# A change to a kernel

A Trainium2 kernel in Tile for eight cores. Each change is traced through the code before it is run; then its result is given, and at the end why.

## The inputs

From the reference program:

~~~python
kernel_name = 'mk_vit_tower_postln_d1_tok_img768_r4_d61e68'
~~~

The reference program's inputs, by name, type and shape, before any split over the cores:

~~~text
x: bfloat16 [64, 224, 224, 3]
L0_tok_W: bfloat16 [192, 768]
L0_tok_b: bfloat16 [192]
L0_tok_cls_token: bfloat16 [1, 1, 192]
L0_tok_pos_embed: bfloat16 [1, 197, 192]
L0_attn_w_in: bfloat16 [768, 192]
L0_attn_w_conv: bfloat16 [384, 1, 4]
L0_attn_w_xproj: bfloat16 [33, 384]
L0_attn_w_dt: bfloat16 [384, 1]
L0_attn_b_dt: bfloat16 [384]
L0_attn_a_log: bfloat16 [384, 16]
L0_attn_d_param: bfloat16 [384]
L0_attn_w_out: bfloat16 [192, 384]
L0_ffn_W_qkv: bfloat16 [576, 192]
L0_ffn_b_qkv: bfloat16 [576]
L0_ffn_W_gate: bfloat16 [8, 192]
L0_ffn_b_gate: bfloat16 [8]
L0_ffn_A: bfloat16 [8, 16, 192]
L0_ffn_B_lora: bfloat16 [8, 576, 16]
L0_ffn_W_proj: bfloat16 [192, 192]
L0_ffn_b_proj: bfloat16 [192]
~~~

## The kernel

This version passes the check below. Parts that the changes do not touch are left out, as marked.

~~~python
from concourse import mybir
BF = mybir.dt.bfloat16
F32 = mybir.dt.float32
F16 = mybir.dt.float16
F32R = mybir.dt.float32r
AL = mybir.AluOpType
AF = mybir.ActivationFunctionType
AX = mybir.AxisListType
NIMG = 8
T = 197
TP = 198
KA, KB = 116, 82
SHIFT = 24.0
QS = (0, 98)
KW = (98, 99)
def input_shard_spec():
    return {"x": (("core_a", "core_b", "hbm"), None, None, None)}
def kernel(tc, ins, outs):
    nc = tc.nc
    out = outs[0]
    mm, tr = nc.tensor.matmul, nc.tensor.transpose
    V, S, G = nc.vector, nc.scalar, nc.gpsimd
    from contextlib import ExitStack
    with ExitStack() as st:
        cp = st.enter_context(tc.sbuf_pool(name="cp", bufs=1))
        wk = st.enter_context(tc.sbuf_pool(name="wk", bufs=2))
        w4 = st.enter_context(tc.sbuf_pool(name="w4", bufs=4))
        pu = st.enter_context(tc.psum_pool(name="pu", bufs=2))
        py = st.enter_context(tc.psum_pool(name="py", bufs=1))
# ... lines 30 to 32 left out
        def psf(p, n):
            t = pm.tile([128, 512], F32, name="mm", tag="mm")
            return t[:p, :n]
        def psb(p, n):
            t = pm.tile([128, 1024], BF, name="mb", tag="mm")
            return t[:p, :n]
        def psh(p, n):
            t = pm.tile([128, 1024], F16, name="mh", tag="mm")
            return t[:p, :n]
        x = ins["x"]
        xts = {}
        def load_x(b):
            for h in range(2):
                t = wk.tile([98, 768], BF, name="xt", tag="xt", bufs=4)
                src = x[b, h * 112:(h + 1) * 112, :, :].rearrange("(i r) (j w) c -> i j r (w c)", r=16, w=16)
                for i in range(7):
                    nc.sync.dma_start(out=t[i * 14:(i + 1) * 14, :].rearrange("p (r q) -> p r q", r=16), in_=src[i])
                xts[b, h] = t
        wtok = ld.tile([96, 2, 768], BF, name="wtok")
        nc.sync.dma_start(out=wtok[:], in_=ins["L0_tok_W"].rearrange("(m p) k -> p m k", p=96))
        load_x(0)
        pos = ld.tile([99, 2, 192], BF, name="pos")
        for h in range(2):
            nc.gpsimd.dma_start(out=pos[:, h, :], in_=ins["L0_tok_pos_embed"][0, QS[h]:QS[h] + 99, :])
        tokb = ld.tile([96, 2], BF, name="tokb")
        nc.gpsimd.dma_start(out=tokb[:], in_=ins["L0_tok_b"].rearrange("(m p) -> p m", p=96))
        clsT = ld.tile([96, 2], BF, name="clsT")
        nc.gpsimd.dma_start(out=clsT[:], in_=ins["L0_tok_cls_token"][0, 0, :].rearrange("(m p) -> p m", p=96))
        win = ld.tile([128, 6, 192], BF, name="win")
        nc.sync.dma_start(out=win[:], in_=ins["L0_attn_w_in"].rearrange("(j p) k -> p j k", p=128))
        wcv = ld.tile([128, 3, 4], BF, name="wcv")
        nc.sync.dma_start(out=wcv[:], in_=ins["L0_attn_w_conv"].rearrange("(j p) o k -> p j (o k)", p=128))
        wxp = ld.tile([33, 384], BF, name="wxp")
        nc.sync.dma_start(out=wxp[:], in_=ins["L0_attn_w_xproj"][:, :])
        wdtb = ld.tile([128, 3], BF, name="wdtb")
        nc.sync.dma_start(out=wdtb[:], in_=ins["L0_attn_w_dt"].rearrange("(j p) o -> p (j o)", p=128))
        bdt = cp.tile([128, 3], BF, name="bdt")
        nc.sync.dma_start(out=bdt[:], in_=ins["L0_attn_b_dt"].rearrange("(j p) -> p j", p=128))
        alog = ld.tile([128, 3, 16], BF, name="alog")
        nc.sync.dma_start(out=alog[:], in_=ins["L0_attn_a_log"].rearrange("(j p) n -> p j n", p=128))
        dpar = ld.tile([128, 3], BF, name="dpar")
        nc.sync.dma_start(out=dpar[:], in_=ins["L0_attn_d_param"].rearrange("(j p) -> p j", p=128))
        load_x(1)
        wout = ld.tile([96, 2, 384], BF, name="wout")
        nc.sync.dma_start(out=wout[:], in_=ins["L0_attn_w_out"].rearrange("(m p) k -> p m k", p=96))
        wqkv = ld.tile([96, 6, 192], BF, name="wqkv")
        nc.sync.dma_start(out=wqkv[:], in_=ins["L0_ffn_W_qkv"].rearrange("(m p) k -> p m k", p=96))
        wg = ld.tile([8, 192], BF, name="wg")
        nc.sync.dma_start(out=wg[:], in_=ins["L0_ffn_W_gate"][:, :])
        la = ld.tile([128, 192], BF, name="la")
        nc.sync.dma_start(out=la[:], in_=ins["L0_ffn_A"].rearrange("n r d -> (n r) d"))
        lb = ld.tile([96, 6, 8, 16], BF, name="lb")
        for j in range(6):
            nc.sync.dma_start(out=lb[:, j], in_=ins["L0_ffn_B_lora"][:, j * 96:(j + 1) * 96, :].rearrange("n p r -> p n r"))
        wpj = ld.tile([96, 2, 192], BF, name="wpj")
        nc.sync.dma_start(out=wpj[:], in_=ins["L0_ffn_W_proj"].rearrange("(m p) k -> p m k", p=96))
        ones = ld.tile([128, 128], BF, name="ones")
        V.memset(ones[:], 1.0)
        ident = cp.tile([128, 128], BF, name="ident")
        G.affine_select(out=ident[:], in_=ones[:], pattern=[[-1, 128]], compare_op=AL.is_equal, fill=0.0, base=0, channel_multiplier=1)
        identf = cp.tile([128, 128], F32, name="identf")
        V.tensor_copy(identf[:], ident[:])
        identh = cp.tile([128, 128], F16, name="identh")
        V.tensor_copy(identh[:], ident[:])
        identr = cp.tile([128, 128], F32R, name="identr")
        V.tensor_copy(identr[:], ident[:])
        identc = cp.tile([128, 96], BF, name="identc")
        V.memset(identc[96:128], 0.0)
        V.tensor_copy(identc[:96], ident[:96, :96])
        mhalf = cp.tile([128, 2], F32, name="mhalf")
        V.memset(mhalf[:], -0.5)
        sht = cp.tile([128, 1], F32, name="sht")
        V.memset(sht[:], -SHIFT)
        wtr = ld.tile([96, 2, 768], BF, name="wtr")
# ... lines 107 to 109 left out
        wtT = cp.tile([128, 6, 192], BF, name="wtT")
# ... lines 111 to 117 left out
        posT = cp.tile([96, 2, T], F32, name="posT")
        ps = psb(96, 400).rearrange("p (m t) -> p m t", m=2)
# ... lines 120 to 122 left out
        tokbf = cp.tile([96, 2], F32, name="tokbf")
# ... lines 124 to 127 left out
        wcvf = ld.tile([128, 3, 4], F32, name="wcvf")
        V.tensor_copy(wcvf[:], wcv[:])
        dgC = cp.tile([128, 3, 4, 128], F32R, name="dgC")
# ... lines 131 to 133 left out
        wiT = cp.tile([128, 2, 768], BF, name="wiT")
# ... lines 135 to 141 left out
        wdt = cp.tile([128, 3], F32, name="wdt")
        V.tensor_copy(wdt[:], wdtb[:])
        onesh = cp.tile([33, 128], F16, name="onesh")
        V.memset(onesh[:], 1.0)
        wxf = cp.tile([128, 3, 80], F32R, name="wxf")
        V.tensor_scalar(wxf[:], ones[:, 0:80].unsqueeze(1).to_broadcast([128, 3, 80]), 0.0, None, op0=AL.mult)
        ps = psb(128, 108).rearrange("p (j k) -> p j k", j=3)
# ... lines 149 to 153 left out
        amat = cp.tile([128, 3, 16], F32, name="amat")
        S.activation(amat[:], alog[:], AF.Exp)
        V.tensor_scalar(amat[:], amat[:], -1.0, None, op0=AL.mult)
        dparf = cp.tile([128, 3], F32, name="dparf")
        V.tensor_copy(dparf[:], dpar[:])
        dgD = cp.tile([128, 3, 128], F32R, name="dgD")
        for j in range(3):
            V.tensor_scalar(dgD[:, j, :], ident[:], dparf[:, j:j + 1], None, op0=AL.mult)
        xT = [cp.tile([128, 6, 2, T], BF, name=f"xT{p}") for p in range(1)]
        ab = [cp.tile([128, 2, 4, TP], F32, name=f"ab{p}") for p in range(3)]
        h1T = [cp.tile([128, 2, T], F16, name=f"h1T{p}") for p in range(3)]
# ... lines 165 to 171 left out
        hhs = [cp.tile([128, 2, 2, TP], BF, name=f"hh{p}") for p in range(3)]
        hls = [cp.tile([128, 2, 2, TP], BF, name=f"hl{p}") for p in range(3)]
# ... lines 174 to 176 left out
        x0r = [cp.tile([128, 2, 4 + TP], F32R, name=f"x0r{p}") for p in range(2)]
        for t in x0r:
            V.tensor_scalar(t[:, :, 0:4], ones[:, 0:8].rearrange("p (a b) -> p a b", a=2), 0.0, None, op0=AL.mult)
        Mp = [[cp.tile([128, 16, k], F16, name=f"M{p}{k}") for k in (KA, KB)] for p in range(4)]
        dTp = [cp.tile([128, 4, 384], F16, name=f"dT{p}") for p in range(2)]
# ... lines 182 to 186 left out
        W = {}
        def late_setup():
            woT = cp.tile([128, 3, 192], F32R, name="woT")
# ... lines 190 to 196 left out
            wq = cp.tile([128, 2, 2, 12, 32], BF, name="wq")
            wv = cp.tile([128, 2, 12, 17], BF, name="wv")
# ... lines 199 to 201 left out
            blq = cp.tile([128, 2, 12, 32], BF, name="blq")
            blv = cp.tile([128, 12, 17], BF, name="blv")
# ... lines 204 to 228 left out
            wga = cp.tile([128, 2, 136], BF, name="wga")
# ... lines 230 to 232 left out
            for m in range(2):
                tr(ps[:, m, 0:8], wg[:, m * 96:(m + 1) * 96], ident[:8, :8])
                tr(ps[:, m, 8:136], la[:, m * 96:(m + 1) * 96], ident[:])
            S.copy(wga[:96], ps)
            yield
            wpT = cp.tile([96, 2, 192], BF, name="wpT")
            ps = psb(96, 384).rearrange("p (m k) -> p m k", m=2)
            for m in range(2):
                for j in range(2):
                    tr(ps[:, m, j * 96:(j + 1) * 96], wpj[:, j, m * 96:(m + 1) * 96], ident[:96, :96])
            S.copy(wpT[:], ps)
            rI = cp.tile([128, 192], BF, name="rI")
            G.memset(rI[96:128], 0.0)
            G.memset(rI[:96, 0:96], 0.0)
            G.tensor_copy(rI[:96, 96:192], ident[:96, :96])
            nc.sync.dma_start(out=rI[96:97, :], in_=ins["L0_ffn_b_proj"].rearrange("(o n) -> o n", o=1))
            W.update(wq=wq, wv=wv, blq=blq, blv=blv, wga=wga, wpT=wpT, rI=rI)
            yield
        def fl(ap):
            return ap.rearrange("p b t -> p (b t)")
        def front(p, r):
            halves = [(bb, h) for bb in range(2) for h in range(2)]
            pend = None
            for bb, h in halves:
                xt = xts[2 * p + bb, h]
                if pend is not None:
                    pend()
                ps = psb(128, 588).rearrange("p (k t) -> p k t", k=6)
                for k in range(6):
                    tr(ps[:, k, :], xt[:, k * 128:(k + 1) * 128], ident[:98, :98])
                dst = xT[0][:, :, bb, 1 + h * 98:1 + h * 98 + 98]
                pend = (lambda d=dst, q=ps: S.copy(d, q))
                yield
            pend()
            if p < 3:
                load_x(2 * p + 2)
                load_x(2 * p + 3)
            yield
            hh, hl = hhs[p % 3], hls[p % 3]
            r.update(hh=hh, hl=hl)
            def embed(m):
                ps = psf(96, 394)
                for k in range(6):
                    mm(ps, wtT[:, k, m * 96:(m + 1) * 96], xT[0][:, k].rearrange("p b t -> p (b t)"), start=(k == 0), stop=(k == 5))
                return ps
            def hadd(m, ps):
                hf = wk.tile([96, 2, T], F32, name="hf", tag="th", bufs=2)
                V.tensor_tensor(hf[:], ps.rearrange("p (b t) -> p b t", b=2), posT[:, m:m + 1, :].to_broadcast([96, 2, T]), op=AL.add)
                return hf
            def hsplit(m, hf):
                S.copy(hh[:96, m, :, 0:T], hf[:])
                G.tensor_tensor(hl[:96, m, :, 0:T], hf[:], hh[:96, m, :, 0:T], op=AL.subtract)
            e0 = embed(0)
            yield
            f0 = hadd(0, e0)
            e1 = embed(1)
            yield
            hsplit(0, f0)
            f1 = hadd(1, e1)
            yield
            hsplit(1, f1)
            yield
            yield from mamba_in(p, r)
        def inproj(r, c):
            ps = psf(128, 2 * TP)
            i = 0
            for m in range(2):
                for t in (r["hh"], r["hl"]):
                    mm(ps, wiT[:, m, c * 128:(c + 1) * 128], fl(t[:, m]), start=(i == 0), stop=(i == 3))
                    i += 1
            return ps
        def silu(dst, ps):
            th = wk.tile([128, 2 * TP], F32, name="th", tag="th", bufs=2)
            S.activation(th[:], ps, AF.Tanh)
            V.scalar_tensor_tensor(dst, th[:], 1.0, ps, op0=AL.add, op1=AL.mult)
        def zgate(r):
            r["zs"] = [None] * 3
            for j in range(3):
                ps = inproj(r, 3 + j)
                yield
                zs = wk.tile([128, 2, TP], F32, name="zs", tag="zs", bufs=3)
                silu(fl(zs[:]), ps)
                r["zs"][j] = zs
                yield
        def mamba_in(p, r):
            xs = [wk.tile([128, 2, TP], F32R, name="xs", tag="xs", bufs=5) for _ in range(3)]
            x0 = [None] * 3
            def split(j, ps):
                x0[j] = x0r[j % 2]
                S.copy(x0[j][:, :, 4:], ps.rearrange("p (b t) -> p b t", b=2))
            def conv(j):
                ps = psf(128, 2 * TP)
                for k in range(4):
                    mm(ps, dgC[:, j, k, :], x0[j][:, :, 1 + k:1 + k + TP], start=(k == 0), stop=(k == 3))
                return ps
            i0 = inproj(r, 0)
            yield
            split(0, i0)
            i1 = inproj(r, 1)
            yield
            split(1, i1)
            c0 = conv(0)
            yield
            silu(fl(xs[0][:]), c0)
            i2 = inproj(r, 2)
            yield
            split(2, i2)
            c1 = conv(1)
            yield
            silu(fl(xs[1][:]), c1)
            c2 = conv(2)
            yield
            silu(fl(xs[2][:]), c2)
            yield
            ps = psf(80, 2 * TP)
            for j in range(3):
                mm(ps, wxf[:, j, :], fl(xs[j][:]), start=(j == 0), stop=(j == 2))
            yield
            pj = wk.tile([80, 2, TP], F16, name="pj", tag="pj")
            S.copy(fl(pj[:]), ps)
            scr = nc.dram_tensor(f"cscr{p}", [2, 16, TP], F16)
            nc.sync.dma_start(out=scr[:, :, :].rearrange("b n t -> n b t"), in_=pj[64:80])
            cbcs = []
            for bb in range(2):
                cbc = wk.tile([128, 16, TP], F16, name="cbc", tag="cbc", bufs=4)
                nc.sync.dma_start(out=cbc[:].rearrange("p n t -> p (n t)"),
                                  in_=scr[bb:bb + 1].rearrange("o n t -> o (n t)").to_broadcast([128, 16 * TP]))
                cbcs.append(cbc)
            yield
            bps = psh(KA, 64).rearrange("p (i b n) -> p i b n", n=16, b=2)
            bT = wk.tile([KA, 2, 2, 16], F16, name="bT", tag="bT")
            for bb in range(2):
                tr(bps[:, 0, bb, :], pj[0:16, bb, 0:KA], identh[:16, :16])
                tr(bps[:KB, 1, bb, :], pj[0:16, bb, KA:TP], identh[:16, :16])
            yield
            V.tensor_copy(bT[:, 0], bps[:, 0])
            V.tensor_copy(bT[:KB, 1], bps[:KB, 1])
            dt = [wk.tile([128, 2, TP], F32, name="dt", tag="dt", bufs=4) for _ in range(3)]
            dtx = wk.tile([128, 3, 2, TP], F16, name="dtx", tag="dtx", bufs=1)
            ps = psf(128, 2 * TP)
            mm(ps, onesh[32:33, :], fl(pj[32:33]), start=True, stop=True)
            yield
            for j in range(3):
                S.activation(fl(dt[j][:]), ps, AF.Softplus, scale=wdt[:, j:j + 1], bias=bdt[:, j:j + 1])
            yield
            Ms = []
            def mk(bb, i):
                if i == 0:
                    Ms.append([])
                k = (KA, KB)[i]
                Mt = Mp[(2 * p + bb) % 4][i]
                G.affine_select(out=Mt[:k], in_=bT[:k, i, bb].unsqueeze(2).to_broadcast([k, 16, k]),
                                pattern=[[0, 16], [-1, k]], compare_op=AL.is_equal, fill=0.0, base=0, channel_multiplier=1)
                Ms[bb].append(Mt)
            V.tensor_tensor(fl(dtx[:, 0]), fl(dt[0][:]), fl(xs[0][:]), op=AL.mult)
            mk(0, 0)
            yield
            V.tensor_tensor(fl(dtx[:, 1]), fl(dt[1][:]), fl(xs[1][:]), op=AL.mult)
            V.tensor_tensor(fl(dtx[:, 2]), fl(dt[2][:]), fl(xs[2][:]), op=AL.mult)
            yield
            dT = dTp[p % 2]
            pend = None
            for bb in range(2):
                for i, (o, k) in enumerate(((0, KA), (KA, KB))):
                    if pend:
                        pend()
                    ps = psh(k, 384)
                    for j in range(3):
                        tr(ps[:, j * 128:(j + 1) * 128], dtx[:, j, bb, o:o + k], identh[:])
                    pend = (lambda d=dT[:k, 2 * bb + i, :], q=ps: S.copy(d, q))
                    if (bb, i) != (0, 0):
                        mk(bb, i)
                    yield
            pend()
            r.update(xs=xs, cbc=cbcs, M=Ms, dt=dt, dT=dT)
            yield
        def dec(g):
            p, q = divmod(g, 24)
            j, q = divmod(q, 8)
            return p, j, q // 2, q % 2
        ub, hb, gb, yb = {}, {}, {}, {}
        def emit_exp(k, half):
            p, j, nq, _ = dec(2 * k)
            a = ab[k % 3]
            for n in (2 * half, 2 * half + 1):
                S.activation(a[:, :, n, 1:], res[p]["dt"][j][:, :, 1:], AF.Exp, scale=amat[:, j, 4 * nq + n:4 * nq + n + 1])
        def emit_u(g):
            p, j, nq, bb = dec(g)
            r = res[p]
            u = pu.tile([128, 1024], F32, name="u")
            MA, MB = r["M"][bb]
            la_ = r["dT"][:, bb * 2, j * 128:(j + 1) * 128]
            lb_ = r["dT"][:, bb * 2 + 1, j * 128:(j + 1) * 128]
            n0 = nq * 4
            uv = u[:, 0:4 * TP].rearrange("p (s t) -> p s t", t=TP)
            mm(uv[:, 0:3, 0:KA], la_, MA[:, n0:n0 + 3, :], start=True, stop=True)
            mm(uv[:, 3, 0:KA], la_, MA[:, n0 + 3, :], start=True, stop=True)
            mm(uv[:, 0:2, KA:], lb_, MB[:, n0:n0 + 2, :], start=True, stop=True)
            mm(uv[:, 2:4, KA:], lb_, MB[:, n0 + 2:n0 + 4, :], start=True, stop=True)
            ub[g] = u
        def emit_scan(g):
            p, j, nq, bb = dec(g)
            H = w4.tile([128, 4, TP], F32R, name="H", bufs=4)
            a = ab[(g // 2) % 3]
            V.tensor_tensor_scan(H[:].rearrange("p s t -> p (s t)"), a[:, bb].rearrange("p s t -> p (s t)"),
                                 ub.pop(g)[:, 0:4 * TP], 0.0, op0=AL.mult, op1=AL.add)
            hb[g] = H
        def emit_mult(g):
            p, j, nq, bb = dec(g)
            H = hb[g]
            G.tensor_tensor(H[:], H[:], res[p]["cbc"][bb][:, 4 * nq:4 * nq + 4, :], op=AL.mult)
        def emit_y(g):
            p, j, nq, bb = dec(g)
            H = hb.pop(g)
            if nq == 0 and bb == 0:
                yps = py.tile([128, 512], F32, name="yps")
                mm(yps[:, :2 * TP], dgD[:, j, :], fl(res[p]["xs"][j][:]), start=True, stop=False)
                yb[0] = yps
            yps = yb[0]
            for s in range(4):
                mm(yps[:, bb * TP:(bb + 1) * TP], identr[:], H[:, s, :], start=False, stop=(nq == 3 and s == 3 and bb == 1))
        def emit_yz(g):
            p, j, nq, bb = dec(g)
            if nq == 3 and bb == 1:
                if j == 0:
                    res[p]["yz"] = wk.tile([128, 3, 2, TP], F32R, name="yz", tag="yz", bufs=1)
                V.tensor_tensor(fl(res[p]["yz"][:, j]), yb[0][:, :2 * TP], fl(res[p]["zs"][j][:]), op=AL.mult)
        def lnorm(ps, dst, box):
            hs = at.tile([99, 2, 192], F32, name="hs", tag="hs")
            dst = hs if dst is None else dst
            box.append(hs)
            S.copy(hs[:], ps)
            stt = w4.tile([99, 2, 6], F32, name="stt")
            mv = w4.tile([99, 2, 2], F32, name="mv")
            rs = w4.tile([99, 2], F32, name="rs")
            for h in range(2):
                V.bn_stats(stt[:, h, :], hs[:, h, :])
                V.bn_aggr(mv[:, h, :], stt[:, h, :])
            yield
            G.tensor_scalar(rs[:], mv[:, :, 1], 1e-5, None, op0=AL.add)
            G.tensor_tensor(rs[:], rs[:], mhalf[:99], op=AL.pow)
            yield
            for h in range(2):
                V.tensor_scalar(dst[:, h, :], hs[:, h, :], mv[:, h, 0:1], rs[:, h:h + 1], op0=AL.subtract, op1=AL.mult)
            yield
        def transp(src, dt_, idn):
            t = pm.tile([128, 512 if dt_ == F32 else 1024], dt_, name="mt", tag="mm")
            ps = t[:96, :400].rearrange("p (m t) -> p m t", m=2)
            for m in range(2):
                for h in range(2):
                    tr(ps[:, m, QS[h]:QS[h] + KW[h]], src[:KW[h], h, m * 96:(m + 1) * 96], idn[:KW[h], :KW[h]])
            return ps[:, :, :T]
        lock = [False]
        def attn(p, bb):
            r = res[p]
            b = 2 * p + bb
            for _ in range(3 * bb):
                yield
            yz = r["yz"]
            mine = at.tile([99, 2, 192], BF, name="mine", tag="mine")
            ps = psf(99, 384).rearrange("p (h e) -> p h e", h=2)
            for h in range(2):
                for j in range(3):
                    mm(ps[:, h, :], yz[:, j, bb, QS[h]:QS[h] + 99], W["woT"][:, j, :], start=(j == 0), stop=False)
                for m in range(2):
                    for i, t in enumerate((r["hh"], r["hl"])):
                        mm(ps[:, h, m * 96:(m + 1) * 96], t[:, m, bb, QS[h]:QS[h] + 99], ident[:, :96], start=False, stop=(m == 1 and i == 1))
            yield
            box = []
            yield from lnorm(ps, None, box)
            h1 = box[0]
            hT1 = h1T[b % 3]
            ps = transp(h1, F32, identf)
            yield
            S.copy(hT1[:96], ps)
            hL = at.tile([96, 2, T], F16, name="hL", tag="hL")
            V.tensor_tensor(hL[:], ps, hT1[:96], op=AL.subtract)
            yield
            ps = psf(99, 272).rearrange("p (h e) -> p h e", h=2)
            for h in range(2):
                for m in range(2):
                    kk = 96 + m
                    mm(ps[:, h, :], hT1[:, m, QS[h]:QS[h] + 99], W["wga"][:, m, :], start=(m == 0), stop=False)
                for m in range(2):
                    mm(ps[:, h, 0:8], hL[:, m, QS[h]:QS[h] + 99], W["wga"][:96, m, 0:8], start=False, stop=(m == 1))
            yield
            gl = at.tile([99, 2, 136], F32, name="gl", tag="gl")
            S.copy(gl[:], ps)
            mx = w4.tile([99, 2, 8], F32, name="mx")
            for h in range(2):
                V.max(mx[:, h, :], gl[:, h, 0:8])
            ex = w4.tile([99, 2, 8], F32, name="ex")
            V.tensor_tensor(ex[:], gl[:, :, 0:8], mx[:, :, 0:1].to_broadcast([99, 2, 8]), op=AL.subtract)
            yield
            S.activation(ex[:], ex[:], AF.Exp)
            sm = w4.tile([99, 2, 1], F32, name="sm")
            V.reduce_sum(sm[:], ex[:], axis=AX.X)
            V.reciprocal(sm[:], sm[:])
            mk = w4.tile([99, 2, 8], F32, name="mk")
            V.tensor_tensor(mk[:], gl[:, :, 0:8], mx[:, :, 1:2].to_broadcast([99, 2, 8]), op=AL.is_ge)
            V.tensor_tensor(mk[:], mk[:], ex[:], op=AL.mult)
            V.tensor_tensor(mk[:], mk[:], sm[:].to_broadcast([99, 2, 8]), op=AL.mult)
            ad = at.tile([99, 2, 128], F16, name="ad", tag="ad")
            for h in range(2):
                V.tensor_tensor(ad[:, h].rearrange("p (n r) -> p n r", r=16), gl[:, h, 8:136].rearrange("p (n r) -> p n r", r=16),
                                mk[:, h, :].unsqueeze(2).to_broadcast([99, 8, 16]), op=AL.mult)
            yield
            ps = psh(128, 200)
            for h in range(2):
                tr(ps[:, QS[h]:QS[h] + KW[h]], ad[:KW[h], h, :], identh[:KW[h], :KW[h]])
            yield
            adT = at.tile([128, T], F16, name="adT", tag="adT")
            S.copy(adT[:], ps[:, :T])
            yield
            ps = psf(99, 408).rearrange("p (h e) -> p h e", h=2)
            for h in range(2):
                for m in range(2):
                    kk = 96 + m
                    mm(ps[:, h, :], hT1[:, m, QS[h]:QS[h] + 99], W["wv"][:, m].rearrange("p h c -> p (h c)"), start=(m == 0), stop=False)
                mm(ps[:, h, :], adT[:, QS[h]:QS[h] + 99], W["blv"][:].rearrange("p h c -> p (h c)"), start=False, stop=True)
            yield
            v = at.tile([99, 2, 12, 17], F16, name="v", tag="v")
            S.copy(v[:].rearrange("p h a c -> p h (a c)"), ps)
            qk = at.tile([128, 3, 2, T], F16, name="qk", tag="qk")
            on = at.tile([99, 2, 12, 16], F16, name="on", tag="on")
            def qkp(g):
                ps = psf(128, 394).rearrange("p (i t) -> p i t", i=2)
                for i in range(2):
                    for m in range(2):
                        kk = 96 + m
                        mm(ps[:, i, :], W["wq"][:, m, i, 4 * g:4 * g + 4].rearrange("p h c -> p (h c)"), hT1[:, m, :], start=(m == 0), stop=False)
                    mm(ps[:, i, :], W["blq"][:, i, 4 * g:4 * g + 4].rearrange("p h c -> p (h c)"), adT[:], start=False, stop=True)
                return ps
            def score(hd):
                g, jj = hd // 4, hd % 4
                ps = psf(99, 394).rearrange("p (k t) -> p k t", k=2)
                for kh in range(2):
                    mm(ps[:, kh, :], qk[32 * jj:32 * jj + 32, g, 1, QS[kh]:QS[kh] + 99], qk[32 * jj:32 * jj + 32, g, 0, :], start=True, stop=True)
                return ps
            def pv(g, P):
                O = pm.tile([128, 512], F32, name="O", tag="mm")
                Ov = O[:99, :136].rearrange("p (h a c) -> p h a c", h=2, c=17)
                for jj in range(4):
                    for qh in range(2):
                        for kh in range(2):
                            mm(Ov[:, qh, jj, :], P[:KW[kh], jj, kh, QS[qh]:QS[qh] + 99], v[:KW[kh], kh, 4 * g + jj, :], start=(kh == 0), stop=(kh == 1))
                return Ov
            def norm(g, Ov):
                rl = w4.tile([99, 2, 4, 1], F32, name="rl")
                V.reciprocal(rl[:], Ov[:, :, :, 16:17])
                V.tensor_tensor(on[:, :, 4 * g:4 * g + 4, :], Ov[:, :, :, 0:16], rl[:].to_broadcast([99, 2, 4, 16]), op=AL.mult)
            q0 = qkp(0)
            yield
            S.copy(qk[:, 0], q0)
            q1 = qkp(1)
            yield
            S.copy(qk[:, 1], q1)
            q2 = qkp(2)
            yield
            S.copy(qk[:, 2], q2)
            sc = score(0)
            yield
            Ps, O = [None] * 3, None
            for hd in range(12):
                g, jj = divmod(hd, 4)
                if jj == 0:
                    Ps[g] = w4.tile([99, 4, 2, T], BF, name="P", bufs=3)
                S.activation(Ps[g][:, jj], sc, AF.Exp, bias=sht[:99], scale=0.25)
                if jj == 3:
                    yield
                    O = pv(g, Ps[g])
                    yield
                    norm(g, O)
                if hd < 11:
                    sc = score(hd + 1)
                yield
            ps = transp(on[:].rearrange("p h a c -> p h (a c)"), F16, identh)
            yield
            oT = at.tile([96, 2, T], F16, name="oT", tag="oT")
            S.copy(oT[:], ps)
            yield
            ps = psf(99, 384).rearrange("p (h e) -> p h e", h=2)
            for h in range(2):
                mm(ps[:, h, :], hT1[:, 1, QS[h]:QS[h] + 99], W["rI"][:], start=True, stop=False)
                for m in range(2):
                    mm(ps[:, h, :], oT[:, m, QS[h]:QS[h] + 99], W["wpT"][:, m, :], start=False, stop=False)
                mm(ps[:, h, 0:96], hT1[:, 0, QS[h]:QS[h] + 99], identc[:], start=False, stop=True)
            yield
            yield from lnorm(ps, mine, [])
            while lock[0]:
                yield
            lock[0] = True
            every = at.tile([99, 8, 384], BF, name="every", tag="every", bufs=1)
# ... lines 626 to 636 left out
        def zfront(p):
            yield from zgate(res[p])
            if p < 3:
                yield from front(p + 1, res[p + 1])
        class Bg:
            def __init__(self, gen, rate):
                self.gen, self.rate, self.acc, self.done = gen, rate, 0.0, False
            def hop(self):
                if not self.done:
                    try:
                        next(self.gen)
                    except StopIteration:
                        self.done = True
                return not self.done
        def drain(bs):
            while any([b.hop() for b in bs]):
                pass
        res = [dict() for _ in range(4)]
        ET = mybir.EngineType
        with tc.manual_schedule(engines={ET.PE, ET.Activation, ET.DVE, ET.Pool}):
            drain([Bg(front(0, res[0]), 1)])
            bg = []
            fronts = None
            setup = Bg(late_setup(), 0.5)
            N = 96
            for half in range(2):
                emit_exp(0, half)
            emit_u(0)
            attns = []
            for i in range(N + 4):
                p, q = divmod(i, 24)
                if i < N and q == 0:
                    drain([b for b in bg if b is fronts])
                    if p == 1:
                        drain([setup])
                        ld_cm.__exit__(None, None, None)
                        at = st.enter_context(tc.sbuf_pool(name="at", bufs=2, reuse_waits="tile"))
                    bg = [b for b in bg if not b.done]
                    if p == 0:
                        bg.append(setup)
                    fronts = Bg(zfront(p), 1.6)
                    bg.append(fronts)
                if q == 4 and p > 0 and i < N:
                    drain(attns)
                    attns = [Bg(attn(p - 1, bb), 1.85 + 0.1 * bb) for bb in range(2)]
                    bg += attns
                if i + 1 < N:
                    if q == 23:
                        drain([fronts])
                    emit_u(i + 1)
                if 0 <= i - 1 < N:
                    emit_mult(i - 1)
                if 0 <= i - 4 < N:
                    emit_yz(i - 4)
                for b in bg:
                    b.acc += b.rate
                    if b.acc >= 1:
                        b.acc -= 1
                        b.hop()
                if i < N:
                    emit_scan(i)
                    k = i // 2 + 1
                    if 2 * k < N:
                        if k % 12 == 0:
                            drain([fronts])
                        emit_exp(k, i % 2)
                if 0 <= i - 3 < N:
                    emit_y(i - 3)
                for b in bg:
                    if b.acc >= 1:
                        b.acc -= 1
                        b.hop()
            drain(attns)
            drain([Bg(attn(3, bb), 1) for bb in range(2)])
~~~

## The check

Each version is built for the chip and then run in the instruction-level simulator with its race detector on. The run must end, and the outputs must be finite and agree with the reference within bounds. A version can fail by a data race, a semaphore race, a deadlock, NaN or inf, wrong values, a read of memory that it has not written, or a refusal by the build. The simulator fills memory that was never written with NaN and refuses most reads of bytes that still belong to an earlier tile. Tile gives a tile its slot at its first write; tiles of one tag take their slots in the order in which the code first writes them, while other ready work may be reordered; a deadlock over slots is found when the kernel is built.

## Change 1, to the kernel above

~~~diff
--- before.py
+++ after.py
@@ -251,53 +251,38 @@
         def fl(ap):
             return ap.rearrange("p b t -> p (b t)")
         def front(p, r):
-            halves = [(bb, h) for bb in range(2) for h in range(2)]
-            pend = None
-            for bb, h in halves:
-                xt = xts[2 * p + bb, h]
-                if pend is not None:
-                    pend()
-                ps = psb(128, 588).rearrange("p (k t) -> p k t", k=6)
-                for k in range(6):
-                    tr(ps[:, k, :], xt[:, k * 128:(k + 1) * 128], ident[:98, :98])
-                dst = xT[0][:, :, bb, 1 + h * 98:1 + h * 98 + 98]
-                pend = (lambda d=dst, q=ps: S.copy(d, q))
-                yield
-            pend()
+            for bb in range(2):
+                for h in range(2):
+                    xt = xts[2 * p + bb, h]
+                    ps = psb(128, 588).rearrange("p (k t) -> p k t", k=6)
+                    for k in range(6):
+                        tr(ps[:, k, :], xt[:, k * 128:(k + 1) * 128], ident[:98, :98])
+                    S.copy(xT[0][:, :, bb, 1 + h * 98:1 + h * 98 + 98], ps)
+                yield
             if p < 3:
                 load_x(2 * p + 2)
                 load_x(2 * p + 3)
-            yield
             hh, hl = hhs[p % 3], hls[p % 3]
             r.update(hh=hh, hl=hl)
-            def embed(m):
+            hf = []
+            for m in range(2):
                 ps = psf(96, 394)
                 for k in range(6):
                     mm(ps, wtT[:, k, m * 96:(m + 1) * 96], xT[0][:, k].rearrange("p b t -> p (b t)"), start=(k == 0), stop=(k == 5))
-                return ps
-            def hadd(m, ps):
-                hf = wk.tile([96, 2, T], F32, name="hf", tag="th", bufs=2)
-                V.tensor_tensor(hf[:], ps.rearrange("p (b t) -> p b t", b=2), posT[:, m:m + 1, :].to_broadcast([96, 2, T]), op=AL.add)
-                return hf
-            def hsplit(m, hf):
-                S.copy(hh[:96, m, :, 0:T], hf[:])
-                G.tensor_tensor(hl[:96, m, :, 0:T], hf[:], hh[:96, m, :, 0:T], op=AL.subtract)
-            e0 = embed(0)
-            yield
-            f0 = hadd(0, e0)
-            e1 = embed(1)
-            yield
-            hsplit(0, f0)
-            f1 = hadd(1, e1)
-            yield
-            hsplit(1, f1)
+                f = wk.tile([96, 2, T], F32, name="hf", tag="th", bufs=2)
+                V.tensor_tensor(f[:], ps.rearrange("p (b t) -> p b t", b=2), posT[:, m:m + 1, :].to_broadcast([96, 2, T]), op=AL.add)
+                hf.append(f)
+            yield
+            for m in range(2):
+                S.copy(hh[:96, m, :, 0:T], hf[m][:])
+                G.tensor_tensor(hl[:96, m, :, 0:T], hf[m][:], hh[:96, m, :, 0:T], op=AL.subtract)
             yield
             yield from mamba_in(p, r)
         def inproj(r, c):
             ps = psf(128, 2 * TP)
             i = 0
-            for m in range(2):
-                for t in (r["hh"], r["hl"]):
+            for t in (r["hh"], r["hl"]):
+                for m in range(2):
                     mm(ps, wiT[:, m, c * 128:(c + 1) * 128], fl(t[:, m]), start=(i == 0), stop=(i == 3))
                     i += 1
             return ps
@@ -309,45 +294,32 @@
             r["zs"] = [None] * 3
             for j in range(3):
                 ps = inproj(r, 3 + j)
-                yield
                 zs = wk.tile([128, 2, TP], F32, name="zs", tag="zs", bufs=3)
                 silu(fl(zs[:]), ps)
                 r["zs"][j] = zs
                 yield
         def mamba_in(p, r):
             xs = [wk.tile([128, 2, TP], F32R, name="xs", tag="xs", bufs=5) for _ in range(3)]
-            x0 = [None] * 3
-            def split(j, ps):
-                x0[j] = x0r[j % 2]
-                S.copy(x0[j][:, :, 4:], ps.rearrange("p (b t) -> p b t", b=2))
+            def xin(j):
+                S.copy(x0r[j % 2][:, :, 4:], inproj(r, j).rearrange("p (b t) -> p b t", b=2))
             def conv(j):
                 ps = psf(128, 2 * TP)
                 for k in range(4):
-                    mm(ps, dgC[:, j, k, :], x0[j][:, :, 1 + k:1 + k + TP], start=(k == 0), stop=(k == 3))
-                return ps
-            i0 = inproj(r, 0)
-            yield
-            split(0, i0)
-            i1 = inproj(r, 1)
-            yield
-            split(1, i1)
-            c0 = conv(0)
-            yield
-            silu(fl(xs[0][:]), c0)
-            i2 = inproj(r, 2)
-            yield
-            split(2, i2)
-            c1 = conv(1)
-            yield
-            silu(fl(xs[1][:]), c1)
-            c2 = conv(2)
-            yield
-            silu(fl(xs[2][:]), c2)
+                    mm(ps, dgC[:, j, k, :], x0r[j % 2][:, :, 1 + k:1 + k + TP], start=(k == 0), stop=(k == 3))
+                silu(fl(xs[j][:]), ps)
+            xin(0)
+            yield
+            conv(0)
+            xin(1)
+            yield
+            conv(1)
+            xin(2)
+            yield
+            conv(2)
             yield
             ps = psf(80, 2 * TP)
             for j in range(3):
                 mm(ps, wxf[:, j, :], fl(xs[j][:]), start=(j == 0), stop=(j == 2))
-            yield
             pj = wk.tile([80, 2, TP], F16, name="pj", tag="pj")
             S.copy(fl(pj[:]), ps)
             scr = nc.dram_tensor(f"cscr{p}", [2, 16, TP], F16)
@@ -359,19 +331,19 @@
                                   in_=scr[bb:bb + 1].rearrange("o n t -> o (n t)").to_broadcast([128, 16 * TP]))
                 cbcs.append(cbc)
             yield
+            while p > 0 and now[0] < 24 * (p - 1) + 15:
+                yield
             bps = psh(KA, 64).rearrange("p (i b n) -> p i b n", n=16, b=2)
             bT = wk.tile([KA, 2, 2, 16], F16, name="bT", tag="bT")
             for bb in range(2):
                 tr(bps[:, 0, bb, :], pj[0:16, bb, 0:KA], identh[:16, :16])
                 tr(bps[:KB, 1, bb, :], pj[0:16, bb, KA:TP], identh[:16, :16])
-            yield
             V.tensor_copy(bT[:, 0], bps[:, 0])
             V.tensor_copy(bT[:KB, 1], bps[:KB, 1])
             dt = [wk.tile([128, 2, TP], F32, name="dt", tag="dt", bufs=4) for _ in range(3)]
             dtx = wk.tile([128, 3, 2, TP], F16, name="dtx", tag="dtx", bufs=1)
             ps = psf(128, 2 * TP)
             mm(ps, onesh[32:33, :], fl(pj[32:33]), start=True, stop=True)
-            yield
             for j in range(3):
                 S.activation(fl(dt[j][:]), ps, AF.Softplus, scale=wdt[:, j:j + 1], bias=bdt[:, j:j + 1])
             yield
@@ -384,26 +356,21 @@
                 G.affine_select(out=Mt[:k], in_=bT[:k, i, bb].unsqueeze(2).to_broadcast([k, 16, k]),
                                 pattern=[[0, 16], [-1, k]], compare_op=AL.is_equal, fill=0.0, base=0, channel_multiplier=1)
                 Ms[bb].append(Mt)
-            V.tensor_tensor(fl(dtx[:, 0]), fl(dt[0][:]), fl(xs[0][:]), op=AL.mult)
             mk(0, 0)
-            yield
-            V.tensor_tensor(fl(dtx[:, 1]), fl(dt[1][:]), fl(xs[1][:]), op=AL.mult)
-            V.tensor_tensor(fl(dtx[:, 2]), fl(dt[2][:]), fl(xs[2][:]), op=AL.mult)
+            for j in range(3):
+                V.tensor_tensor(fl(dtx[:, j]), fl(dt[j][:]), fl(xs[j][:]), op=AL.mult)
             yield
             dT = dTp[p % 2]
-            pend = None
             for bb in range(2):
                 for i, (o, k) in enumerate(((0, KA), (KA, KB))):
-                    if pend:
-                        pend()
+                    if (bb, i) != (0, 0):
+                        mk(bb, i)
                     ps = psh(k, 384)
                     for j in range(3):
                         tr(ps[:, j * 128:(j + 1) * 128], dtx[:, j, bb, o:o + k], identh[:])
-                    pend = (lambda d=dT[:k, 2 * bb + i, :], q=ps: S.copy(d, q))
-                    if (bb, i) != (0, 0):
-                        mk(bb, i)
-                    yield
-            pend()
+                    S.copy(dT[:k, 2 * bb + i, :], ps)
+                    if i == 0 or bb == 0:
+                        yield
             r.update(xs=xs, cbc=cbcs, M=Ms, dt=dt, dT=dT)
             yield
         def dec(g):
@@ -467,11 +434,11 @@
             rs = w4.tile([99, 2], F32, name="rs")
             for h in range(2):
                 V.bn_stats(stt[:, h, :], hs[:, h, :])
+            for h in range(2):
                 V.bn_aggr(mv[:, h, :], stt[:, h, :])
             yield
             G.tensor_scalar(rs[:], mv[:, :, 1], 1e-5, None, op0=AL.add)
             G.tensor_tensor(rs[:], rs[:], mhalf[:99], op=AL.pow)
-            yield
             for h in range(2):
                 V.tensor_scalar(dst[:, h, :], hs[:, h, :], mv[:, h, 0:1], rs[:, h:h + 1], op0=AL.subtract, op1=AL.mult)
             yield
@@ -486,8 +453,6 @@
         def attn(p, bb):
             r = res[p]
             b = 2 * p + bb
-            for _ in range(3 * bb):
-                yield
             yz = r["yz"]
             mine = at.tile([99, 2, 192], BF, name="mine", tag="mine")
             ps = psf(99, 384).rearrange("p (h e) -> p h e", h=2)
@@ -497,13 +462,11 @@
                 for m in range(2):
                     for i, t in enumerate((r["hh"], r["hl"])):
                         mm(ps[:, h, m * 96:(m + 1) * 96], t[:, m, bb, QS[h]:QS[h] + 99], ident[:, :96], start=False, stop=(m == 1 and i == 1))
-            yield
             box = []
             yield from lnorm(ps, None, box)
             h1 = box[0]
             hT1 = h1T[b % 3]
             ps = transp(h1, F32, identf)
-            yield
             S.copy(hT1[:96], ps)
             hL = at.tile([96, 2, T], F16, name="hL", tag="hL")
             V.tensor_tensor(hL[:], ps, hT1[:96], op=AL.subtract)
@@ -511,11 +474,9 @@
             ps = psf(99, 272).rearrange("p (h e) -> p h e", h=2)
             for h in range(2):
                 for m in range(2):
-                    kk = 96 + m
                     mm(ps[:, h, :], hT1[:, m, QS[h]:QS[h] + 99], W["wga"][:, m, :], start=(m == 0), stop=False)
                 for m in range(2):
                     mm(ps[:, h, 0:8], hL[:, m, QS[h]:QS[h] + 99], W["wga"][:96, m, 0:8], start=False, stop=(m == 1))
-            yield
             gl = at.tile([99, 2, 136], F32, name="gl", tag="gl")
             S.copy(gl[:], ps)
             mx = w4.tile([99, 2, 8], F32, name="mx")
@@ -526,11 +487,11 @@
             yield
             S.activation(ex[:], ex[:], AF.Exp)
             sm = w4.tile([99, 2, 1], F32, name="sm")
-            V.reduce_sum(sm[:], ex[:], axis=AX.X)
-            V.reciprocal(sm[:], sm[:])
             mk = w4.tile([99, 2, 8], F32, name="mk")
             V.tensor_tensor(mk[:], gl[:, :, 0:8], mx[:, :, 1:2].to_broadcast([99, 2, 8]), op=AL.is_ge)
+            V.reduce_sum(sm[:], ex[:], axis=AX.X)
             V.tensor_tensor(mk[:], mk[:], ex[:], op=AL.mult)
+            V.reciprocal(sm[:], sm[:])
             V.tensor_tensor(mk[:], mk[:], sm[:].to_broadcast([99, 2, 8]), op=AL.mult)
             ad = at.tile([99, 2, 128], F16, name="ad", tag="ad")
             for h in range(2):
@@ -540,17 +501,14 @@
             ps = psh(128, 200)
             for h in range(2):
                 tr(ps[:, QS[h]:QS[h] + KW[h]], ad[:KW[h], h, :], identh[:KW[h], :KW[h]])
-            yield
             adT = at.tile([128, T], F16, name="adT", tag="adT")
             S.copy(adT[:], ps[:, :T])
             yield
             ps = psf(99, 408).rearrange("p (h e) -> p h e", h=2)
             for h in range(2):
                 for m in range(2):
-                    kk = 96 + m
                     mm(ps[:, h, :], hT1[:, m, QS[h]:QS[h] + 99], W["wv"][:, m].rearrange("p h c -> p (h c)"), start=(m == 0), stop=False)
                 mm(ps[:, h, :], adT[:, QS[h]:QS[h] + 99], W["blv"][:].rearrange("p h c -> p (h c)"), start=False, stop=True)
-            yield
             v = at.tile([99, 2, 12, 17], F16, name="v", tag="v")
             S.copy(v[:].rearrange("p h a c -> p h (a c)"), ps)
             qk = at.tile([128, 3, 2, T], F16, name="qk", tag="qk")
@@ -559,16 +517,15 @@
                 ps = psf(128, 394).rearrange("p (i t) -> p i t", i=2)
                 for i in range(2):
                     for m in range(2):
-                        kk = 96 + m
                         mm(ps[:, i, :], W["wq"][:, m, i, 4 * g:4 * g + 4].rearrange("p h c -> p (h c)"), hT1[:, m, :], start=(m == 0), stop=False)
                     mm(ps[:, i, :], W["blq"][:, i, 4 * g:4 * g + 4].rearrange("p h c -> p (h c)"), adT[:], start=False, stop=True)
-                return ps
-            def score(hd):
+                S.copy(qk[:, g], ps)
+            def score(hd, P):
                 g, jj = hd // 4, hd % 4
                 ps = psf(99, 394).rearrange("p (k t) -> p k t", k=2)
                 for kh in range(2):
                     mm(ps[:, kh, :], qk[32 * jj:32 * jj + 32, g, 1, QS[kh]:QS[kh] + 99], qk[32 * jj:32 * jj + 32, g, 0, :], start=True, stop=True)
-                return ps
+                S.activation(P[:, jj], ps, AF.Exp, bias=sht[:99], scale=0.25)
             def pv(g, P):
                 O = pm.tile([128, 512], F32, name="O", tag="mm")
                 Ov = O[:99, :136].rearrange("p (h a c) -> p h a c", h=2, c=17)
@@ -576,38 +533,36 @@
                     for qh in range(2):
                         for kh in range(2):
                             mm(Ov[:, qh, jj, :], P[:KW[kh], jj, kh, QS[qh]:QS[qh] + 99], v[:KW[kh], kh, 4 * g + jj, :], start=(kh == 0), stop=(kh == 1))
-                return Ov
-            def norm(g, Ov):
                 rl = w4.tile([99, 2, 4, 1], F32, name="rl")
                 V.reciprocal(rl[:], Ov[:, :, :, 16:17])
                 V.tensor_tensor(on[:, :, 4 * g:4 * g + 4, :], Ov[:, :, :, 0:16], rl[:].to_broadcast([99, 2, 4, 16]), op=AL.mult)
-            q0 = qkp(0)
-            yield
-            S.copy(qk[:, 0], q0)
-            q1 = qkp(1)
-            yield
-            S.copy(qk[:, 1], q1)
-            q2 = qkp(2)
-            yield
-            S.copy(qk[:, 2], q2)
-            sc = score(0)
-            yield
-            Ps, O = [None] * 3, None
-            for hd in range(12):
-                g, jj = divmod(hd, 4)
-                if jj == 0:
-                    Ps[g] = w4.tile([99, 4, 2, T], BF, name="P", bufs=3)
-                S.activation(Ps[g][:, jj], sc, AF.Exp, bias=sht[:99], scale=0.25)
-                if jj == 3:
+            yield
+            qkp(0)
+            yield
+            qkp(1)
+            yield
+            P = w4.tile([99, 4, 2, T], BF, name="P", bufs=3)
+            score(0, P)
+            score(1, P)
+            yield
+            qkp(2)
+            yield
+            score(2, P)
+            score(3, P)
+            yield
+            for g in range(3):
+                old = P
+                pv(g, old)
+                if g < 2:
+                    P = w4.tile([99, 4, 2, T], BF, name="P", bufs=3)
+                    score(4 * g + 4, P)
                     yield
-                    O = pv(g, Ps[g])
+                    score(4 * g + 5, P)
+                    score(4 * g + 6, P)
                     yield
-                    norm(g, O)
-                if hd < 11:
-                    sc = score(hd + 1)
+                    score(4 * g + 7, P)
                 yield
             ps = transp(on[:].rearrange("p h a c -> p h (a c)"), F16, identh)
-            yield
             oT = at.tile([96, 2, T], F16, name="oT", tag="oT")
             S.copy(oT[:], ps)
             yield
@@ -617,7 +572,6 @@
                 for m in range(2):
                     mm(ps[:, h, :], oT[:, m, QS[h]:QS[h] + 99], W["wpT"][:, m, :], start=False, stop=False)
                 mm(ps[:, h, 0:96], hT1[:, 0, QS[h]:QS[h] + 99], identc[:], start=False, stop=True)
-            yield
             yield from lnorm(ps, mine, [])
             while lock[0]:
                 yield
@@ -635,9 +589,16 @@
                 nc.sync.dma_start(out=ov[QS[h]:QS[h] + KW[h], :, b, :], in_=ev[:KW[h], :, h, :])
             yield
         def zfront(p):
-            yield from zgate(res[p])
-            if p < 3:
-                yield from front(p + 1, res[p + 1])
+            z = zgate(res[p])
+            for _ in range(2):
+                next(z)
+                yield
+            f = front(p + 1, res[p + 1]) if p < 3 else iter([0] * 4)
+            for _ in range(3):
+                next(f)
+                yield
+            yield from z
+            yield from f
         class Bg:
             def __init__(self, gen, rate):
                 self.gen, self.rate, self.acc, self.done = gen, rate, 0.0, False
@@ -652,59 +613,53 @@
             while any([b.hop() for b in bs]):
                 pass
         res = [dict() for _ in range(4)]
+        now = [0]
         ET = mybir.EngineType
         with tc.manual_schedule(engines={ET.PE, ET.Activation, ET.DVE, ET.Pool}):
             drain([Bg(front(0, res[0]), 1)])
-            bg = []
-            fronts = None
+            bg, fronts, attns = [], None, []
             setup = Bg(late_setup(), 0.5)
             N = 96
             for half in range(2):
                 emit_exp(0, half)
             emit_u(0)
-            attns = []
             for i in range(N + 4):
                 p, q = divmod(i, 24)
+                now[0] = i
                 if i < N and q == 0:
-                    drain([b for b in bg if b is fronts])
                     if p == 1:
                         drain([setup])
                         ld_cm.__exit__(None, None, None)
                         at = st.enter_context(tc.sbuf_pool(name="at", bufs=2, reuse_waits="tile"))
                     bg = [b for b in bg if not b.done]
+                    fronts = Bg(zfront(p), 1)
+                    bg.append(fronts)
                     if p == 0:
                         bg.append(setup)
-                    fronts = Bg(zfront(p), 1.6)
-                    bg.append(fronts)
                 if q == 4 and p > 0 and i < N:
                     drain(attns)
-                    attns = [Bg(attn(p - 1, bb), 1.85 + 0.1 * bb) for bb in range(2)]
+                    attns = [Bg(attn(p - 1, bb), 1) for bb in range(2)]
                     bg += attns
                 if i + 1 < N:
-                    if q == 23:
+                    if q == 22:
                         drain([fronts])
                     emit_u(i + 1)
-                if 0 <= i - 1 < N:
-                    emit_mult(i - 1)
+                if i < N:
+                    k = i // 2 + 1
+                    if 2 * k < N:
+                        emit_exp(k, i % 2)
                 if 0 <= i - 4 < N:
                     emit_yz(i - 4)
+                if i < N:
+                    emit_scan(i)
                 for b in bg:
                     b.acc += b.rate
                     if b.acc >= 1:
                         b.acc -= 1
                         b.hop()
-                if i < N:
-                    emit_scan(i)
-                    k = i // 2 + 1
-                    if 2 * k < N:
-                        if k % 12 == 0:
-                            drain([fronts])
-                        emit_exp(k, i % 2)
+                if 0 <= i - 1 < N:
+                    emit_mult(i - 1)
                 if 0 <= i - 3 < N:
                     emit_y(i - 3)
-                for b in bg:
-                    if b.acc >= 1:
-                        b.acc -= 1
-                        b.hop()
             drain(attns)
             drain([Bg(attn(3, bb), 1) for bb in range(2)])
~~~

### Trace

1. Hunks, in order.
 - `front`: the `pend` pipeline becomes two hops of two transposes and copies; the third hop holds `load_x` and both embeds with both `hf` tiles (tag `th`, bufs=2); the fourth holds the hh/hl split.
 - `inproj`: the accumulation goes over hh, then hl.
 - `zgate`: one yield per j instead of two (tags `th`, `zs`, `mm`).
 - `mamba_in`: `xin`/`conv` fused; several yields removed; a wait on `now[0]` before `bps`; dtx, `mk` and dT reordered.
 - `lnorm`: bn_aggr split from bn_stats; a yield dropped.
 - `attn`: stagger and yields dropped, unused `kk` dropped, softmax statistics reordered, `score` does its own Exp, `pv` its own norm, the P loop is rewritten (tag `P`, bufs=3).
 - `zfront`: two hops of `zgate`, three of `front(p+1)`, then the rest of each.
 - Main loop: `now`, rates 1, drain at q == 22 instead of 23, emit_exp before emit_scan, one hop per iteration, emit_mult after the hops.

2. `front` transposes and PSUM. Each `ps` from `psb` is now copied by `S.copy(xT[0][:, :, bb, ...], ps)` in the same hop, so no `mm` slot is held across a yield. `load_x(2 * p + 2)` follows the last `tr` from the four `xt` slots in code order, so their release never depends on later code. Closed.

3. The `hf` tiles. In the third hop the loop runs m=0 and m=1, each with `f = wk.tile([96, 2, T], F32, name="hf", tag="th", bufs=2)`, written by `V.tensor_tensor(f[:], ...)`. After that hop both slots of `th` hold data. The readers are `S.copy(hh[:96, m, :, 0:T], hf[m][:])` and the `G.tensor_tensor(hl...)`, one hop later. Question: does any tile of tag `th` get its first write between these two hops? In `front(0)`, drained alone, no: the split follows directly. For later fronts the answer depends on `zfront`, step 8.

4. `inproj`: the four matmuls still have start at i=0 and stop at i=3, with weight and operand indexed by the same m. The sum is only reordered. Closed.

5. `mamba_in`. x0r: xin(0) writes x0r[0], conv(0) reads it, xin(1) writes x0r[1], conv(1) reads it, xin(2) overwrites x0r[0] after conv(0) in code. Columns 0:4 keep their setup zeros. Tile orders the write after the read.
 - `xs` has 5 slots: the third tile of p+1 takes the slot of xs[p][0], last read by emit_y(24p) at i=24p+3. `conv(2)` comes after hop 7, so later.
 - `dt` has 4 slots: the third tile of p+1 takes the slot of dt[p][1], last read by emit_exp(12p+7, 1) at i=24p+13. The wait holds until i=24p+15, so the release is earlier in code.
 - The wait ends: the drain at q == 22 runs with now = 24p+22, above 24p+15. No endless Python loop.

6. Main loop, first, middle and last trips. At i=22, k=12 and emit_exp reads res[1]["dt"]; the drain at q == 22 stands above it. emit_u(24) is at i=23, later still. By the drain at i=94 zfront(3) is already done.
 - H: scan(i) takes the slot of H[i-4], whose emit_y was in iteration i-1. Four live tiles, four slots.
 - u: u[i+1] takes the slot of u[i-1], scanned in iteration i-1.
 - ab: both halves of k are written at i=2k-2 and 2k-1, before scan(2k).
 - py: emit_yz(g) at i=g+4 stands before emit_y(g+1) in the same iteration. Closed.

7. `zs`, bufs=3: zs[p][2] reuses the slot of zs[p-1][2], read by emit_yz(24p-1) at i=24p+3. If z2 were the third hop (i=24p+2) its slot would be freed only by later code. `zfront` delays z2 to the sixth hop, i=24p+5. So this tag closes, and the delay is what closes it.

8. `zfront` by hand, p=0, fronts at rate 1, one hop per i.
 - i=0: z j=0, whose `th` is written by Tanh and read by the scalar_tensor_tensor in the same hop.
 - i=1: z j=1, likewise.
 - i=2: front(1), bb=0. i=3: front(1), bb=1.
 - i=4: the third `next(f)`: the two embeds, f0 and f1 first written, both `th` slots taken, yield.
 - i=5: `yield from z` resumes zgate at j=2: `silu(fl(zs[:]), ps)` makes `th = wk.tile([128, 2 * TP], F32, name="th", tag="th", bufs=2)` and issues `S.activation(th[:], ps, AF.Tanh)`.
 - i=6: z ends, `yield from f` reaches the split, which reads f0 and f1.
 So a third `th` tile is written at i=5 while both slots hold tiles whose only readers are issued at i=6.

9. Can the slot still be freed? f0 is released after all its accessors: the DVE add, the ACT copy into hh and the Pool subtraction. The ACT copy stands behind the Tanh in ACT program order. The block is `tc.manual_schedule(engines={ET.PE, ET.Activation, ET.DVE, ET.Pool})`, which names ACT, so its order is taken as the code's; the Trainium skill likewise gives ScalarE a strict FIFO queue. Tanh waits for f0's slot, f0's release waits for the copy into hh, and that copy waits behind Tanh. f1 is in the same position, since its copy also comes after Tanh. The cycle is closed.
 Would hoisting the copy rescue it? Only if ready ACT work were reordered inside the manual block; the explicit `now` guard for `dt` and the placing of z2 in step 7 both rely on code order there.
 Does an earlier drain move the split forward? The drain at q == 22 is at i=22, too late; setup's drain is at p == 1. Nothing between i=4 and i=5 advances `fronts`.
 In the code before the change, `yield from zgate(res[p])` ran to its end before `front` started, so the two users of `th` never interleaved like this.

10. `attn`, briefly. `yz` (bufs=1) is read in the first hop at i=24p+4, before the next first write at i=24p+11. `hs` (bufs=2): the order is two first norms, then two second ones; h1 of each is read by `transp` well before. P, bufs=3: `pv(g, old)` precedes the new P in code, so at most three are live. The score for heads 4g+4 to 4g+7 fills jj 0 to 3 before the next `pv`; for g=0, heads 0 to 3 are filled before the loop, heads 2 and 3 after qkp(2). The softmax reorder keeps each read after its write. `bn_aggr` still follows both `bn_stats`. Lines 626 to 636 and parts of late_setup are left out and play no part.

11. Weighing. No value fault or unwritten read appears in the printed lines. The one fault is tag `th`: two slots, two live `hf` tiles and a third first write ahead of their readers on ACT, met already at i=5 and again for p=1 and p=2. It holds on every run if the manual order is kept, and it would show when the kernel is built. The forecast is a deadlock over slots; the remaining doubt is whether the builder could move the two ACT copies ahead of the Tanh.

Verdict before the run: it deadlocks (chance of passing: 6 in 100).

### Result

The version deadlocked.

~~~text
concourse.bass_interp.DeadlockException: Deadlock detected!
Tile th_755 (needed by I-756, InstActivation from kernel.py::291) is waiting for a slot of tag 'th' (without tag= or offset=, a tile's tag is its name) of pool 'wk' (bufs=2); all of that tag's slots are held by hf_724, hf_733.
Tile u_792 (needed by I-793, InstMatmult from kernel.py::395) is waiting for a slot of tag 'u' (without tag= or offset=, a tile's tag is its name) of pool 'pu' (bufs=2); all of that tag's slots are held by u_740, u_774.
Tile xt_1291 (needed by I-1292, InstDMACopy from kernel.py::49) is waiting for a slot of tag 'xt' (without tag= or offset=, a tile's tag is its name) of pool 'wk' (bufs=4); all of that tag's slots are held by xt_685, xt_693, xt_701, xt_709.
If the tiles on a line above must be live at the same time, raise bufs= for their tag or give some of them another tag.
Core 0, ins I-757, InstTensorScalarPtr from kernel.py::292 deadlocked waiting for instruction I-756, InstActivation from kernel.py::291 to complete in instruction I-757
Core 0, ins I-763, InstTensorCopy from kernel.py::218 deadlocked waiting for instruction I-756, InstActivation from kernel.py::291 to start in instruction I-763
Core 0, ins I-764, InstTensorCopy from kernel.py::218 deadlocked waiting for instruction I-763, InstTensorCopy from kernel.py::218 to start in instruction I-764
Core 0, ins I-768, InstActivation from kernel.py::227 deadlocked waiting for instruction I-764, InstTensorCopy from kernel.py::218 to start in instruction I-768
Core 0, ins I-779, InstActivation from kernel.py::385 deadlocked waiting for instruction I-768, InstActivation from kernel.py::227 to start in instruction I-779
Core 0, ins I-780, InstActivation from kernel.py::385 deadlocked waiting for instruction I-779, InstActivation from kernel.py::385 to start in instruction I-780
[cut]
~~~

## Trying a fix

Steps 8 and 9 found this fault: th_755, written by the Tanh at line 291, wants a slot of `th` held by hf_724 and hf_733. The `u` and `xt` waits are downstream. The fourth hop of `front` must precede the last hop of `zgate`.

~~~diff
--- before.py
+++ after.py
@@ -595,5 +595,5 @@
                 yield
             f = front(p + 1, res[p + 1]) if p < 3 else iter([0] * 4)
-            for _ in range(3):
+            for _ in range(4):
                 next(f)
                 yield
~~~

The split that reads both `hf` tiles now comes at i=24p+5, before the third `zgate` tile at i=24p+6. The `zs` slot was released by emit_yz(24p-1) at i=24p+3, and `mamba_in` still starts at i=24p+7. For p=3 the four items of `iter([0] * 4)` suffice for four calls. No space is added. The remaining risk is a second fault hidden behind this deadlock, chiefly in `attn` or in left-out lines. Chance of passing: 87 in 100.

The patched version passed the check.

The run confirms that the swap removes the deadlock and that the check finds no second fault behind it; the patched version was not run on a chip. The patch cures the order, and gives up only `zgate` j=2 coming one hop before the split. The cause's "must precede the last hop of `zgate`" is too strong: a separate tag for `hf` would also part the users, given space, as would j=2 before the embeds, at i=24p+4. Neither was run.

## Why change 1 failed

The rule, from the message and the code: a tile's slot must be freed by readers that precede the slot's next claimant wherever both stand on one ordered queue, and no such reader may wait through other queues for that claimant. Here the one queue is ACT under `manual_schedule`.

On a chip. The build stops while the instructions are being ordered, so no program exists and nothing reaches a chip.

The trace in hindsight. Step 8 decided it by going hop by hop, and its order holds. Step 9 closed the cycle through ACT order; its open doubt, whether the builder could move the copies ahead of the Tanh, is settled by the order that the message shows. I-763 and I-764 (line 218) and I-768 (line 227) lie in left-out setup lines, and I-779 and I-780 are Exps of `emit_exp`; each waits for the one before it to start, back to I-756. The two copies of `hf` come after these in the code, in the part of the message that is cut. Recounts hold: xs[p][0] is freed at 24p+3 and dt[p][1] at 24p+13. Step 10's remark that the left-out lines play no part rests on unseen code. No second fault was named, and the patched version passes with the slots that steps 5 to 7 closed left as they were, except that z j=2 moves from i=24p+5 to i=24p+6.

To carry over. When generators that share a pool tag are newly interleaved under a manual schedule, list per hop which slots of the tag stay live across each yield, and check that each reader on the queue of the next first write that needs one of those slots, or on a queue held up by that write, is issued before it.
